# Windowed and global attention layers with gated MLPs and half-step residuals

A Trainium2 kernel in raw Bass, and a series of changes to it. Each change is traced through the code, then its result is given.

Each engine runs its own queue through the same `program`: `local_slot` steps 128-row tiles through windowed attention, `mlp_slot` steps groups of four tiles through the gated MLP, and `global_slot` does the global attention between the second and third of four layers. For a tile, TensorE projects queries and keys into PSUM banks 0 and 1, ScalarE squares them into `sq`, and VectorE forms the rotary products in `qk_cos` and `qk_sin` and sums the squares into `ssq`. GpSimd floors `ssq` into `ssq_floor`, raises it to the power -0.5 into `rnorm` and adds the two products; `norms` on VectorE scales the sum for the transposes that follow. PSUM banks and single buffers such as `ssq_floor` are reused from tile to tile. Each queue starts its instructions in order; every other order comes from semaphores, and most thresholds in the windowed attention count increments per tile, built from `t.n` and `before`.

## The inputs

The reference program's inputs, by name, type and shape:

~~~text
L0_attn_x: float32 [8, 1024, 128]
L0_attn_Wq: float32 [128, 128]
L0_attn_bq: float32 [128]
L0_attn_Wk: float32 [128, 128]
L0_attn_bk: float32 [128]
L0_attn_Wv: float32 [128, 128]
L0_attn_bv: float32 [128]
L0_attn_Wo: float32 [128, 128]
L0_attn_bo: float32 [128]
L0_ffn_wqkv: float32 [2, 128, 1536]
L0_ffn_q_scale: float32 [2, 64]
L0_ffn_k_scale: float32 [2, 64]
L0_ffn_wo: float32 [2, 512, 128]
L0_ffn_ln_g: float32 [2, 128]
L0_ffn_ln_b: float32 [2, 128]
L0_ffn_w1: float32 [2, 128, 682]
L0_ffn_b1: float32 [2, 682]
L0_ffn_w2: float32 [2, 341, 128]
L0_ffn_b2: float32 [2, 128]
~~~

## The kernel

This version passes the check below. Parts that the changes do not touch are left out, as marked.

~~~python
from contextlib import ExitStack
import numpy as np
import concourse.bass as bass
from concourse import mybir
F32 = mybir.dt.float32
BF16 = mybir.dt.bfloat16
ACT = mybir.ActivationFunctionType
ALU = mybir.AluOpType
AX_X = mybir.AxisListType.X
P = 128
HEADS, DH, WIN = 8, 64, 64
INNER = HEADS * DH
HALF = P // 2
DEPTH = 2
LAYERS = 2 * DEPTH
HID = int(P * 4 * 2 / 3)
HID_CHUNKS = [(c, min(P, HID - c)) for c in range(0, HID, P)]
GROUP = 4
GCOLS = GROUP * P
QK_SCALE = 8.0
MASKED = -1e30
HD1 = DH + 1
BANK = 512
KT = WIN + P
VU = P + 3
# ... lines 26 to 39 left out
def window_masks():
    i = np.arange(P)[:, None] % WIN
    j = np.arange(P)[None, :]
    open_ = (j >= i) & (j <= i + WIN)
    first = open_ & (j >= WIN)
    return np.stack([np.tile(np.where(m, 0.0, MASKED), (1, 4)) for m in (first, open_)]).astype(np.float32)
class Tile:
    def __init__(self, L, row, n, m):
        self.L, self.row, self.n, self.m = L, row, n, m
class Group:
    def __init__(self, L, row, n, pairs, i):
        self.L, self.row, self.n, self.pairs, self.i = L, row, n, pairs, i
class Query:
    def __init__(self, k, n, m, par):
        self.k, self.n, self.m, self.par = k, n, m, par
def wait(engine, semaphore, value):
    if value > 0:
        engine.wait_ge(semaphore, value)
def before(t, k, times=1):
    return times * (t.n + 1 - k)
def macaron(nc, x_in, wq_in, bq_in, wk_in, bk_in, wv_in, bv_in, wo_att_in, bo_in,
            wqkv_in, qs_in, ks_in, wo_in, lng_in, lnb_in, w1_in, b1_in, w2_in, b2_in,
            rot_in, mask_in, id_in, out):
    B, N, D = x_in.shape
    MT = N // P
    NT = B * MT
    NG = NT // GROUP
    NP = NG // 2
    NC = len(HID_CHUNKS)
# ... lines 69 to 71 left out
    with ExitStack() as ctx:
        sb = lambda n, s, dt=F32: ctx.enter_context(nc.sbuf_tensor(n, s, dt))
        sem = lambda n: ctx.enter_context(nc.semaphore(n))
        X = sb("X", [P, NT, D])
        Y = sb("Y", [P, NT, D])
# ... lines 77 to 79 left out
        psum = ctx.enter_context(nc.psum_tensor("psum", [P, 8 * BANK], F32))
        def bank(i, lo=0, hi=BANK, rows=slice(0, P)):
            return psum[rows, i * BANK + lo:i * BANK + hi]
        wqkv = sb("wqkv", [P, 3 * INNER])
# ... lines 84 to 178 left out
        def tile_at(L, row):
            return Tile(L, row, L * NT + row, row % MT) if 0 <= row < NT else None
        def group_at(L, row):
            return Group(L, row, L * NG + row, L * NP + row // 2, row % 2) if 0 <= row < NG else None
        def query_at(k):
            return Query(k, k // MT, k % MT, k // MT % 2) if 0 <= k < NT else None
        def over(L):
            return L % DEPTH < DEPTH - 1
        def fills(L, g):
            return over(L) and g - NG >= -4
        def program(local_slot, mlp_slot, global_slot):
            for L in range(LAYERS):
                for s in range(-4 if L == 0 else 0, NT + 2):
                    local_slot(L, s)
                for g in range(1, NG):
                    mlp_slot(L, g)
                if L == DEPTH - 1:
                    for k in range(-1, NT + 3):
                        global_slot(k)
        def early_tile(k):
            return k - NT - 3
        PIECES = [[("x", 0)], [("x", 1)], [("p", 0)], [("p", 1)], [("o", 0)], [("o", 1)], [("o", 2)], []]
        FIRST = {NG - 6: [("w", 0)], NG - 5: [("w", 1)], NG - 4: [("x", 0), ("x", 1)], NG - 3: [("p", 0), ("p", 1)],
                 NG - 2: [("o", 0), ("o", 1)], NG - 1: [("o", 2)]}
        VALUES = [range(0, 3), range(3, 6), range(6, MT)]
        def first_pieces(L, g):
            return FIRST.get(g, []) if L == DEPTH - 1 else []
        def next_pieces(k):
            return [(k // MT + 1,) + piece for piece in PIECES[k % MT]] if 0 <= k < NT - MT else []
        def piece_bank(n):
            return 7 if n else 0
        def two_pairs_from(L):
            return NG - 4 if over(L) else NG - 6 if L < LAYERS - 1 else NG
        def pair(L, g, c):
            k = 3 * (g - two_pairs_from(L)) + c
            if k >= 0:
                return ((2, 3), (4, 5))[k % 2], 3 if k < 2 else 2
            if g == 0:
                return ((0, 1), (4, 6), (0, 1))[c], None
            return ((2, 3), (4, 5), (0, 1))[c], 3
        def x_bank(t):
            return 4 if t.row >= 5 else 1 if t.L else 6
        def v_bank(t):
            return 0 if t.L and t.row < 3 else 5
        def qT_bank(t):
            return 1 if t.L and t.row < 2 else 5
        def norm_units(L, s):
            lo = 2 * (s + 4) + 6
            if L % DEPTH:
                return None
            if s < 0:
                return range(lo, lo + 2)
            return range(s + 14, s + 15) if 0 <= s and s + 14 < NT else None
        block = ctx.enter_context(nc.Block())
        @block.sync
        def _(sp):
            def load_rows(b):
                sp.dma_start(X[:, b * MT:(b + 1) * MT, :], x_rows[b]).then_inc(loaded[b], 16)
            def load_scales(L):
                i = L % DEPTH
                wait(sp, tables_ready, 4 * L)
                sp.dma_start(qks[:, 0, :], qs_in[i:i + 1, :].partition_broadcast(P)).then_inc(scales_in, 16)
                sp.dma_start(qks[:, 1, :], ks_in[i:i + 1, :].partition_broadcast(P)).then_inc(scales_in, 16)
            def load_projections(L):
                i = L % DEPTH
                wait(sp, v_psum, NT * L)
                sp.dma_start(wqkv[:], wqkv_in[i]).then_inc(wa_in, 16)
                wait(sp, attn_ready, NT * L)
                sp.dma_start(wo[:], wo_in[i].rearrange("(c p) n -> p c n", p=P)).then_inc(wa_in, 16)
# ... lines 248 to 259 left out
            def load_output(L):
                i = L % DEPTH
                wait(sp, mlp_ready, NG * L)
                for c, (lo, size) in enumerate(HID_CHUNKS):
                    sp.dma_start(w2[0:size, c, :], w2_in[i, lo:lo + size, :]).then_inc(w2_in_sem, 16)
                sp.dma_start(w2[size:size + 1, c, :], b2_in[i:i + 1, :]).then_inc(w2_in_sem, 16)
            def load_tokens(L, p):
# ... lines 267 to 276 left out
            def load_global():
                sp.wait_ge(pv_ready, NT * DEPTH)
                for i, t in enumerate((wq_in, wk_in, wv_in, wo_att_in)):
                    sp.dma_start(w_att[:, i, :], t).then_inc(w_in, 16)
                for i, t in enumerate((bq_in, bk_in, bv_in)):
                    sp.dma_start(bias[:, i:i + 1], t.rearrange("(p o) -> p o", o=1)).then_inc(w_in, 16)
                sp.dma_start(bo, bo_in.rearrange("(o p) -> o p", o=1)).then_inc(w_in, 16)
            def store(b):
                sp.wait_ge(half_ready, NG + 2 * (b + 1))
                sp.dma_start(out_rows[b], X[:, b * MT:(b + 1) * MT, :]).then_inc(stored, 16)
            def local_slot(L, s):
                if t := tile_at(L, s + 3):
                    wait(sp, v_ready, before(t, 0))
                    sp.dma_start(vprev[WIN:P, t.m % 4], v[0:WIN, t.m % 4]).then_inc(vprev_ready[t.m % 4], 16)
                    lo = v[WIN:P, (t.m - 1) % 4] if t.m else v[0:WIN, 0]
                    sp.dma_start(vprev[0:WIN, t.m % 4], lo).then_inc(vprev_ready[t.m % 4], 16)
                if s == 2:
                    load_output(L)
                if s in (NT - 16, NT - 12, NT - 8):
                    load_tokens(L, (s - NT + 16) // 4)
# ... lines 297 to 309 left out
            def global_slot(k):
                if early_tile(k) >= -4:
                    local_slot(DEPTH, early_tile(k))
            load_rows(0)
            sp.dma_start(ident[:], id_in).then_inc(ident_in, 16)
            sp.dma_start(rot[:], rot_in.rearrange("t (m p) d -> p t m d", p=P)).then_inc(consts_in, 16)
            load_scales(0)
            load_projections(0)
            load_rows(1)
            sp.dma_start(mask32, mask_in.rearrange("t p c -> p t c")).then_inc(consts_in, 16)
            load_gates(0)
            for b in range(2, B):
                load_rows(b)
            sp.wait_ge(consts_done, 3)
            program(local_slot, mlp_slot, global_slot)
            store(B - 1)
            sp.wait_ge(stored, 16 * B)
        @block.gpsimd
        def _(pool):
            def root(t):
                wait(pool, ssq_ready, before(t, 0))
                wait(pool, rnorm_ready, before(t, 1))
                nc.gpsimd.tensor_scalar(ssq_floor[:], ssq[:], 1e-24, None, ALU.max).then_inc(floor_ready, 1)
                pool.wait_ge(floor_ready, t.n + 1)
                wait(pool, qkr_ready, before(t, 1))
                nc.gpsimd.tensor_tensor(rnorm[:], ssq_floor[:], neg_half[:], ALU.pow).then_inc(rnorm_ready, 1)
            def total(t):
                wait(pool, rot_ready, before(t, 0, 4))
                both = qk_cos[:, t.m % 2, :]
                nc.gpsimd.tensor_tensor(both, both, qk_sin[:, t.m % 2, :], ALU.add).then_inc(sum_ready, 1)
            def deviation(L, p):
                pairs = L * NP + p
                wait(pool, eps_ready, pairs + 1)
                wait(pool, z_ready, 2 * GROUP * (pairs - 1))
                nc.gpsimd.tensor_tensor(rstd[:, pairs % 2, :], var_eps[:, pairs % 2, :], neg_half[:, 0:MT],
                                        ALU.pow).then_inc(rstd_ready, 1)
            def normalise(T, rows):
                n, q = len(rows), T % 8
                pool.wait_ge(ln_var, T + n)
                nc.gpsimd.tensor_scalar(ln_rstd[:, q:q + n], ln_moments[:, q:q + n, 1], 1e-5, None,
                                        ALU.add).then_inc(ln_eps, 1)
                units.append(T)
                pool.wait_ge(ln_eps, len(units))
                nc.gpsimd.tensor_tensor(ln_rstd[:, q:q + n], ln_rstd[:, q:q + n], neg_half[:, 0:n],
                                        ALU.pow).then_inc(ln_root, 1)
                pool.wait_ge(ln_root, len(units))
                for i, row in enumerate(rows):
                    nc.gpsimd.tensor_scalar(Y[:, row, :], X[:, row, :], ln_moments[:, q + i, 0:1],
                                            ln_rstd[:, q + i:q + i + 1], ALU.subtract, ALU.mult).then_inc(ln_ready, 1)
            units = []
            def local_slot(L, s):
# ... lines 361 to 369 left out
            def halves(L, g):
                if L == DEPTH - 1 and (t := group_at(L, g)):
                    normalise(NT + t.row * GROUP, range(t.row * GROUP, (t.row + 1) * GROUP))
            def mlp_slot(L, g):
                if fills(L, g):
                    local_slot(L + 1, g - NG)
                halves(L, g - 2)
                if g % 2 == 1 and (g + 3) // 2 < NP:
                    deviation(L, (g + 3) // 2)
            def global_slot(k):
                if k <= 0:
                    halves(DEPTH - 1, NG - 1 + k)
                if NT - 4 <= k < NT - 1:
                    lo = 2 * (k - NT + 4)
                    normalise(2 * NT + lo, range(lo, lo + 2))
                if early_tile(k) >= -4:
                    local_slot(DEPTH, early_tile(k))
            pool.wait_ge(consts_done, 2)
            for lo in (0, 2, 4):
                normalise(lo, range(lo, lo + 2))
            program(local_slot, mlp_slot, global_slot)
        @block.scalar
        def _(act):
            def exponents(t, i):
                act.wait_ge(max_ready, 2 * t.n + i + 1)
                wait(act, probsT_psum, before(t, 1, 2))
                if t.row == 0 and t.L == DEPTH:
                    act.wait_ge(out_psum, NT)
                for c in range(4 * i, 4 * i + 4):
                    last = nc.scalar.activation(probs[:, c * P:(c + 1) * P], bank(3 + i, (c % 4) * P, (c % 4 + 1) * P),
                                                ACT.Exp, bias=neg_max[:, c:c + 1])
                last.then_inc(probs_ready, 1)
            def squares(t, i):
                act.wait_ge(qk_psum, 2 * t.n + i + 1)
                wait(act, ssq_ready, before(t, 1))
                nc.scalar.activation(sq[:, i * INNER:(i + 1) * INNER], bank(i), ACT.Square).then_inc(sq_ready, 1)
            def tokens(t):
                wait(act, staged_T, before(t, 0))
                wait(act, v_psum, before(t, MT - 1))
                x = x_bank(t)
                nc.scalar.copy(hT[0:HALF, t.m * P:(t.m + 1) * P], bank(x, 0, P, slice(0, HALF))).then_inc(hT_ready, 1)
                nc.scalar.copy(hT[HALF:P, t.m * P + 1:(t.m + 1) * P + 1],
                               bank(x, 0, P, slice(HALF, P))).then_inc(hT_ready, 1)
            def outputs(t):
                wait(act, oT_psum, before(t, 0))
                wait(act, attn_ready, before(t, 1))
                nc.scalar.copy(oT, bank(5)).then_inc(oT_ready, 1)
            def values(t):
                wait(act, v_psum, before(t, 0))
                wait(act, pv_ready, before(t, 4))
                if u := tile_at(t.L, t.row - 3):
                    act.wait_ge(vprev_ready[u.m % 4], 32 * (u.n // 4 + 1))
                nc.scalar.copy(v[:, t.m % 4, :, 0:DH], heads(bank(v_bank(t)))).then_inc(v_ready, 1)
            def weights(t, i):
                cols = slice(i * BANK, (i + 1) * BANK)
                act.wait_ge(probsT_psum, 2 * t.n + i + 1)
                wait(act, pv_ready, before(t, 1))
                nc.scalar.copy(probsT[:, cols], bank(6 + i)).then_inc(probsT_ready, 1)
# ... lines 428 to 437 left out
            def normal(t):
                act.wait_ge(zT_psum, t.n + 1)
                wait(act, ag_psum, 3 * t.n)
                nc.scalar.copy(zT, bank(7 if t.row else 0)).then_inc(zT_ready, 1)
            def gated(t, c):
                size = HID_CHUNKS[c][1]
                act.wait_ge(ag_psum, 3 * t.n + c + 1)
                wait(act, hid_ready, 3 * t.n + c - 2)
                if c == 0:
                    act.wait_ge(b1_ready, 2 * t.L + 2)
                nc.scalar.activation(gate[c][0:size, :], bank(pair(t.L, t.row, c)[0][1], rows=slice(0, size)),
                                     ACT.Gelu, bias=b1g[0:size, 1, c:c + 1]).then_inc(gate_ready, 1)
# ... lines 450 to 552 left out
        def _(dve):
            def tables(L):
                dve.wait_ge(scales_in, 32 * (L + 1))
                for t in range(2):
                    nc.vector.tensor_tensor(cos[:, :, t, :], rot[:, t], qks[:, t:t + 1, :].to_broadcast([P, MT, DH]),
                                            ALU.mult).then_inc(tables_ready, 1)
                for e in range(2):
                    for t in range(2):
                        lo, other = e * (DH // 2), (1 - e) * (DH // 2)
                        ins = nc.vector.tensor_tensor(
                            sin[:, :, t, lo:lo + DH // 2], rot[:, 2 + t, :, lo:lo + DH // 2],
                            qks[:, t:t + 1, other:other + DH // 2].to_broadcast([P, MT, DH // 2]), ALU.mult)
                        if e == 1:
                            ins.then_inc(tables_ready, 1)
            def gate_weights(L):
                dve.wait_ge(w1_in_sem, 16 * 9 * (L + 1))
                wait(dve, ag_psum, 3 * NG * L)
                nc.vector.tensor_scalar(w1g[:], w1[:], lng[:, 0:1], None, ALU.mult).then_inc(w1g_ready, 1)
            def gate_biases(L):
                dve.wait_ge(b1_psum, L + 1)
                wait(dve, gate_ready, 3 * NG * L)
                pb = bank(7, 0, 6).rearrange("p (h c) -> p h c", h=2)
                nc.vector.tensor_tensor(b1g[:, :, 0:2], b1[:, :, 0:2], pb[:, :, 0:2], ALU.add).then_inc(b1_ready, 1)
                last = HID_CHUNKS[-1][1]
                nc.vector.tensor_tensor(b1g[0:last, :, 2:3], b1[0:last, :, 2:3], pb[0:last, :, 2:3],
                                        ALU.add).then_inc(b1_ready, 1)
            def sin_part(t, i):
                x, y = (a.rearrange("p (h e d) -> p h e d", h=HEADS, e=2)
                        for a in (bank(i), qk_sin[:, t.m % 2, i * INNER:(i + 1) * INNER]))
                part = sin[:, t.m, i, :].rearrange("p (e d) -> p e d", e=2)
                nc.vector.tensor_tensor(y, x[:, :, ::-1, :],
                                        part.unsqueeze(1).to_broadcast([P, HEADS, 2, DH // 2]),
                                        ALU.mult).then_inc(rot_ready, 1)
            def cos_part(t, i):
                nc.vector.tensor_tensor(heads(qk_cos[:, t.m % 2, i * INNER:(i + 1) * INNER]), heads(bank(i)),
                                        cos[:, t.m, i:i + 1, :].to_broadcast([P, HEADS, DH]),
                                        ALU.mult).then_inc(rot_ready, 1)
            def maxima(t):
                for i in range(2):
                    s = bank(3 + i).rearrange("p (h k) -> p h k", k=P)
                    wait(dve, scores_ready, before(t, 0))
                    wait(dve, probs_ready, before(t, 1, 2))
                    nc.vector.tensor_reduce(neg_max[:, 4 * i:4 * i + 4], s, AX_X, ALU.max,
                                            negate=True).then_inc(max_ready, 1)
            def sums(t):
                wait(dve, pv_ready, before(t, 0))
                wait(dve, o_ready, before(t, 1, 2))
                for i, bk in enumerate((7, 2)):
                    pv = bank(bk, 0, 4 * HD1).rearrange("p (h d) -> p h d", d=HD1)
                    nc.vector.reciprocal(rsum[:, 4 * i:4 * i + 4], pv[:, :, DH]).then_inc(rsum_ready, 1)
            def shares(t):
                dve.wait_ge(rsum_ready, 2 * t.n + 2)
                wait(dve, oT_psum, before(t, 1))
                for i, bk in enumerate((7, 2)):
                    pv = bank(bk, 0, 4 * HD1).rearrange("p (h d) -> p h d", d=HD1)
                    nc.vector.tensor_tensor(
                        heads(o)[:, 4 * i:4 * i + 4, :], pv[:, :, 0:DH],
                        rsum[:, 4 * i:4 * i + 4].unsqueeze(2).to_broadcast([P, 4, DH]),
                        ALU.mult).then_inc(o_ready, 1)
            def norms(t):
                wait(dve, rnorm_ready, before(t, 0))
                wait(dve, sum_ready, before(t, 0))
                wait(dve, qkT_psum, before(t, 1, 2))
                nc.vector.tensor_tensor(heads(qkr[:]), heads(qk_cos[:, t.m % 2, :]),
                                        rnorm[:].unsqueeze(2).to_broadcast([P, 16, DH]),
                                        ALU.mult).then_inc(qkr_ready, 1)
            def queries(t):
                dve.wait_ge(sq_ready, 2 * t.n + 1)
                wait(dve, sum_ready, before(t, 2))
                wait(dve, qkr_ready, before(t, 2))
                if t.row == 0:
                    dve.wait_ge(tables_ready, 4 * t.L + 4)
                    if t.L == DEPTH:
                        dve.wait_ge(g_scores, NT)
                sin_part(t, 0)
                cos_part(t, 0)
            def keys(t):
                dve.wait_ge(sq_ready, 2 * t.n + 2)
                cos_part(t, 1)
                wait(dve, floor_ready, before(t, 1))
                nc.vector.tensor_reduce(ssq[:], sq[:].rearrange("p (h d) -> p h d", d=DH), AX_X,
                                        ALU.add).then_inc(ssq_ready, 1)
                sin_part(t, 1)
            def add_heads(t):
                wait(dve, attn_ready, before(t, 0))
                nc.vector.tensor_tensor(Y[:, t.row, :], bank(3, 0, P), Y[:, t.row, :], ALU.add).then_inc(x1_ready, 1)
            def statistics(L, p):
                pairs = L * NP + p
                hp, q = h[:, pairs % 3], pairs % 2
                dve.wait_ge(h_in[pairs % 3], 48 * (pairs // 3 + 1))
                for m in range(MT):
                    nc.vector.bn_stats(stats[:, m, :], hp[:, m, :]).then_inc(stats_ready, 1)
                dve.wait_ge(stats_ready, MT * (pairs + 1))
                me, se, mo, so = (stats[:, :, i] for i in (1, 2, 4, 5))
                nc.vector.tensor_scalar(half_even[:], me, 0.5, None, ALU.mult).then_inc(var_ready, 1)
                nc.vector.tensor_tensor(spread[:], se, so, ALU.add).then_inc(var_ready, 1)
                dve.wait_ge(var_ready, 6 * pairs + 2)
                nc.vector.scalar_tensor_tensor(out=mean[:, q], in0=mo, scalar=0.5, in1=half_even[:],
                                               op0=ALU.mult, op1=ALU.add).then_inc(var_ready, 1)
                nc.vector.scalar_tensor_tensor(out=half_diff[:], in0=mo, scalar=-0.5, in1=half_even[:],
                                               op0=ALU.mult, op1=ALU.add).then_inc(var_ready, 1)
                nc.vector.tensor_scalar(spread_eps[:], spread[:], 1.0 / P, 1e-5, ALU.mult, ALU.add).then_inc(var_ready, 1)
                dve.wait_ge(var_ready, 6 * pairs + 5)
                nc.vector.tensor_tensor(half_diff_sq[:], half_diff[:], half_diff[:], ALU.mult).then_inc(var_ready, 1)
                dve.wait_ge(var_ready, 6 * pairs + 6)
                wait(dve, rstd_ready, pairs - 1)
                nc.vector.tensor_tensor(var_eps[:, q], half_diff_sq[:], spread_eps[:], ALU.add).then_inc(eps_ready, 1)
            def centre(t):
                dve.wait_ge(rstd_ready, t.pairs + 1)
                wait(dve, zT_psum, t.n - 1)
                for k in range(GROUP):
                    m = t.i * GROUP + k
                    nc.vector.tensor_scalar(z[:, t.i, k, :], h[:, t.pairs % 3, m, :], mean[:, t.pairs % 2, m:m + 1],
                                            rstd[:, t.pairs % 2, m:m + 1], ALU.subtract, ALU.mult).then_inc(z_ready, 1)
            def product(t, c):
                size = HID_CHUNKS[c][1]
                dve.wait_ge(gate_ready, 3 * t.n + c + 1)
                wait(dve, mlp_ready, t.n - 1)
                nc.vector.scalar_tensor_tensor(
                    out=hid[c][0:size, t.i, :], in0=bank(pair(t.L, t.row, c)[0][0], rows=slice(0, size)),
                    scalar=b1g[0:size, 0, c:c + 1], in1=gate[c][0:size, :],
                    op0=ALU.add, op1=ALU.mult).then_inc(hid_ready, 1)
            def moments(T, rows):
                for i, row in enumerate(rows):
                    wait(dve, ln_var, T + i - 7)
                    nc.vector.bn_stats(ln_stats[:, (T + i) % 8, :], X[:, row, :]).then_inc(ln_stat, 1)
                for i, row in enumerate(rows):
                    dve.wait_ge(ln_stat, T + i + 1)
                    wait(dve, ln_ready, T + i - 7)
                    nc.vector.bn_aggr(ln_moments[:, (T + i) % 8, :], ln_stats[:, (T + i) % 8, :]).then_inc(ln_var, 1)
            def half_done(t):
                done = t.L // DEPTH * NG + t.row
                dve.wait_ge(y_ready, t.n + 1)
                xs, ys = (a[:, t.row * GROUP:(t.row + 1) * GROUP, :].rearrange("p m d -> p (m d)") for a in (X, Y))
                nc.vector.scalar_tensor_tensor(out=xs, in0=ys, scalar=0.5, in1=xs, op0=ALU.mult,
                                               op1=ALU.add).then_inc(half_ready, 1)
                if t.L < LAYERS - 1:
                    dve.wait_ge(half_ready, done + 1)
                    moments(NT + t.row * GROUP, range(t.row * GROUP, (t.row + 1) * GROUP))
            def residual(t):
                dve.wait_ge(mlp_ready, t.n + 1)
                y = Y[:, t.row * GROUP:(t.row + 1) * GROUP, :].rearrange("p m d -> p (m d)")
                nc.vector.tensor_tensor(y, bank(6), y, ALU.add).then_inc(y_ready, 1)
                if t.L % DEPTH == DEPTH - 1:
                    half_done(t)
# ... lines 698 to 764 left out
            def prepare(n, kind, i):
                par = n % 2
                if kind == "w" and i == 0:
                    dve.wait_ge(w_in, 16 * 8)
                    dve.wait_ge(pv_ready, NT * DEPTH)
                    dve.wait_ge(scores_ready, NT * DEPTH)
                    nc.vector.tensor_copy(bqv[:, 0, :], bias[:, 0:1].to_broadcast([P, P])).then_inc(wt_ready, 1)
                    nc.vector.tensor_copy(bqv[:, 1, :], bias[:, 2:3].to_broadcast([P, P])).then_inc(wt_ready, 1)
                    nc.vector.memset(vo[:, :, :, P:P + 1], 1.0).then_inc(ones_done, 1)
                    dve.wait_ge(wt_psum, 1)
                    nc.vector.tensor_copy(wt.rearrange("p i d -> p (i d)"), bank(0, 0, 3 * P)).then_inc(wt_ready, 1)
                elif kind == "w":
# ... lines 777 to 780 left out
                    for i, factor in enumerate((1.0, 0.5, -1.0)):
                        nc.vector.tensor_scalar(wvou[:, P + i:P + i + 1], bank(1, 2 * P + 1, 2 * P + 2), factor, None,
                                                ALU.mult).then_inc(fold_ready, 1)
                        nc.vector.tensor_scalar(uoff[:, i:i + 1], bank(1, 2 * P + 2, 2 * P + 3), factor, None,
                                                ALU.mult).then_inc(fold_ready, 1)
                    nc.vector.tensor_copy(bo_all[:], bank(1, 3 * P, 4 * P)).then_inc(fold_ready, 1)
                    dve.wait_ge(fold_ready, 10)
                elif kind == "p":
# ... lines 789 to 791 left out
                    nc.vector.tensor_scalar(g_qT[:, par, i * BANK:(i + 1) * BANK], bank(piece_bank(n)),
                                            qoff[:, 0:1], None, ALU.add).then_inc(proj_ready, 1)
                elif kind == "o":
                    ms = VALUES[i]
# ... lines 796 to 802 left out
            def global_slot(k):
                if k <= 0:
                    residual(group_at(DEPTH - 1, NG - 1 + k))
                if t := query_at(k - 3):
# ... lines 807 to 811 left out
                    nc.vector.scalar_tensor_tensor(out=g_out[:, q, :], in0=acc[:, 0:P], scalar=g_rsum[:, q:q + 1],
                                                   in1=bo_all[:], op0=ALU.mult, op1=ALU.add).then_inc(g_o, 1)
                if t := query_at(k):
                    q = t.m % 2
                    wait(dve, th_full_ready, t.k + 1)
                    nc.vector.scalar_tensor_tensor(out=th_full[:, q, :], in0=th_full[:, q, :], scalar=1.5,
                                                   in1=th_half[:, q, :], op0=ALU.mult, op1=ALU.add).then_inc(mix_ready, 1)
                if u := query_at(k - 3):
                    wait(dve, g_o, u.k + 1)
# ... lines 821 to 823 left out
                if t := query_at(k):
# ... lines 825 to 827 left out
                    nc.vector.scalar_tensor_tensor(out=theta[:, q, :], in0=bank(2 * q, 0, 2 * BANK),
                                                   scalar=shift[:, t.par, t.m, 2:3], in1=th_full[:, q, :],
                                                   op0=ALU.max, op1=ALU.add).then_inc(theta_ready, 1)
                    wait(dve, theta_ready, t.k + 1)
                    nc.vector.tensor_reduce(top[:, q:q + 1], theta[:, q, :], AX_X, ALU.max).then_inc(top_ready, 1)
                    wait(dve, top_ready, t.k + 1)
                    nc.vector.tensor_scalar(bias_top[:, q:q + 1], top[:, q:q + 1], -0.1, None,
                                            ALU.mult).then_inc(bias_ready, 1)
                for n, kind, i in next_pieces(k):
                    prepare(n, kind, i)
                if NT - 4 <= k < NT - 1:
                    lo = 2 * (k - NT + 4)
                    moments(2 * NT + lo, range(lo, lo + 2))
                if early_tile(k) >= -4:
                    local_slot(DEPTH, early_tile(k))
            nc.vector.memset(neg_half[:], -0.5).then_inc(consts_done, 1)
            nc.vector.memset(ones_row[:], 1.0).then_inc(consts_done, 1)
            dve.wait_ge(loaded[0], 16)
            for lo in (0, 2, 4):
                moments(lo, range(lo, lo + 2))
            nc.vector.memset(v[:, :, :, DH:HD1], 1.0).then_inc(consts_done, 1)
            nc.vector.memset(hT[HALF:P, 0:1], 0.0).then_inc(consts_done, 1)
            nc.vector.memset(h[0:1, :, 0, HALF:P], 0.0).then_inc(consts_done, 1)
# ... lines 851 to 862 left out
        def _(pe):
            def gate_offsets(L):
# ... lines 865 to 867 left out
                    pe.wait_ge(vo_ready, 3 * B)
                for half in range(2):
                    for c, (lo, size) in enumerate(HID_CHUNKS):
                        col = half * 3 + c
                        last = nc.tensor.matmul(bank(7, col, col + 1, slice(0, size)),
                                                w1[:, half * HID + lo:half * HID + lo + size], lnb[:, 0:1],
                                                start=True, stop=True)
                last.then_inc(b1_psum, 1)
            def gates(t, c):
                banks, lag = pair(t.L, t.row, c)
                lo, size = HID_CHUNKS[c]
                if c == 0:
                    pe.wait_ge(zT_ready, t.n + 1)
                if t.row == 0 and c == 0:
                    pe.wait_ge(w1g_ready, t.L + 1)
                    pe.wait_ge(rot_ready, 4 * NT * (t.L + 1))
                elif t.row == 0 and c == 1:
                    pe.wait_ge(probs_ready, 2 * NT * (t.L + 1))
                    pe.wait_ge(probsT_ready, 2 * NT * (t.L + 1) - 1)
                elif t.row == 0:
                    pe.wait_ge(hid_ready, 3 * t.n + 1)
                else:
                    pe.wait_ge(hid_ready, 3 * t.n + c + 1 - lag)
                if t.row == 1 and c == 0:
                    pe.wait_ge(x1_ready, NT * (t.L + 1))
                for half in range(2):
                    last = nc.tensor.matmul(bank(banks[half], rows=slice(0, size)),
                                            w1g[:, half * HID + lo:half * HID + lo + size], zT,
                                            start=True, stop=True)
                last.then_inc(ag_psum, 1)
            def normal_transpose(t):
# ... lines 899 to 908 left out
            def combine(t):
# ... lines 910 to 914 left out
                for k in range(GROUP):
                    for c, (lo, size) in enumerate(HID_CHUNKS):
                        rows = size if c < NC - 1 else size + 1
                        last = nc.tensor.matmul(bank(6, k * P, (k + 1) * P),
# ... lines 919 to 921 left out
            def scores(t):
# ... lines 923 to 933 left out
                for w in range(2):
                    for i in range(2):
                        rows, queries = slice(WIN * i, WIN * i + WIN), slice(WIN * w, WIN * w + WIN)
                        nc.tensor.matmul(bank(3 + i, rows=queries), windows16[rows, queries],
                                         mask[rows, 0 if w == 0 and t.m == 0 else 1, :],
                                         start=True, stop=False, skip_group_check=True)
                lo = 0 if t.m else WIN
                for hh in range(4):
                    for i in range(2):
                        rows = slice(DH * i, DH * i + DH)
                        q = qT[rows, t.m % 2, hh, :]
                        k = kT[rows, t.m % 4, hh, :]
                        nc.tensor.matmul(bank(3 + i, hh * P + lo, (hh + 1) * P, slice(0, WIN)), q[:, 0:WIN],
                                         k[:, lo:P], start=False, stop=True, skip_group_check=True)
                        last = nc.tensor.matmul(bank(3 + i, hh * P, (hh + 1) * P, slice(WIN, P)), q[:, WIN:P],
                                                k[:, WIN:KT], start=False, stop=True, skip_group_check=True)
                last.then_inc(scores_ready, 1)
            def tokens_transpose(t):
                if t.L % DEPTH == 0:
                    pe.wait_ge(ln_ready, 2 * NT * (t.L // DEPTH) + t.row + 1)
                else:
                    pe.wait_ge(y_ready, (t.L - 1) * NG + t.row // GROUP + 1)
                if x_bank(t) == 6:
                    wait(pe, hT_ready, before(t, 1, 2))
                elif x_bank(t) == 4:
                    wait(pe, probs_ready, 2 * (t.n - 4))
                elif u := tile_at(t.L, t.row - 3):
                    wait(pe, qT_ready, before(u, 0))
                elif t.row:
                    wait(pe, rot_ready, before(t, 1, 4))
                elif t.L == DEPTH:
                    pe.wait_ge(theta_ready, NT - 1)
                else:
                    wait(pe, hid_ready, 3 * (t.L * NG - 4))
                nc.tensor.transpose(bank(x_bank(t), 0, P), Y[:, t.row, :], ident[:]).then_inc(staged_T, 1)
            def heads_transpose(t):
                wait(pe, o_ready, before(t, 0, 2))
                if u := tile_at(t.L, t.row + 3):
                    wait(pe, qT_ready, before(u, 0))
                else:
                    wait(pe, oT_ready, before(t, 1))
                for c in range(INNER // P):
                    last = nc.tensor.transpose(bank(5, c * P, (c + 1) * P), o[:, c * P:(c + 1) * P], ident[:])
                last.then_inc(oT_psum, 1)
            def weigh_values(t):
                pe.wait_ge(vprev_ready[t.m % 4], 32 * (t.n // 4 + 1))
                wait(pe, o_ready, before(t, 1, 2))
                pe.wait_ge(probsT_ready, 2 * t.n + 2)
                for h in range(HEADS):
                    at_h = (h % 2) * BANK + (h // 2) * P
                    col = (h % 4) * HD1
                    bk = (7, 2)[h // 4]
                    nc.tensor.matmul(bank(bk, col, col + HD1, slice(WIN, P)),
                                     probsT[:, at_h + WIN:at_h + P], v[:, t.m % 4, h, :],
                                     start=True, stop=True)
                    last = nc.tensor.matmul(bank(bk, col, col + HD1, slice(0, WIN)),
                                            probsT[:, at_h:at_h + WIN], vprev[:, t.m % 4, h, :],
                                            start=True, stop=True)
                last.then_inc(pv_ready, 1)
            def project_qk(t, i):
                if t.row == 0 and i == 0:
                    pe.wait_ge(wa_in, 32 * (t.L + 1))
                wait(pe, hT_ready, before(t, 0, 2))
                if i == 1:
                    wait(pe, rot_ready, before(t, 1, 4))
                elif u := tile_at(t.L, t.row - 3):
                    wait(pe, kT_ready, before(u, 0, 2))
                elif t.row == 2 and t.L:
                    wait(pe, v_ready, t.n - 1)
                elif t.row == 0 and t.L == DEPTH:
                    pe.wait_ge(theta_ready, NT - 1)
                else:
                    wait(pe, rot_ready, before(t, 1, 4))
                nc.tensor.matmul(bank(i), hT[:, t.m * P:(t.m + 1) * P], wqkv[:, i * INNER:(i + 1) * INNER],
                                 start=True, stop=True).then_inc(qk_psum, 1)
            def project_v(t):
                if v_bank(t) == 0:
                    wait(pe, rot_ready, 4 * (t.n + 1) + 2)
                elif u := tile_at(t.L, t.row - 5):
                    wait(pe, oT_ready, before(u, 0))
                else:
                    wait(pe, v_ready, before(t, 1))
                    if u := tile_at(t.L, t.row - 2):
                        wait(pe, qT_ready, before(u, 0))
                nc.tensor.matmul(bank(v_bank(t)), hT[:, t.m * P:(t.m + 1) * P], wqkv[:, 2 * INNER:3 * INNER],
                                 start=True, stop=True).then_inc(v_psum, 1)
            def project_out(t):
                wait(pe, oT_ready, before(t, 0))
                if u := tile_at(t.L, t.row + 2):
                    pe.wait_ge(probs_ready, 2 * u.n + 1)
                else:
                    wait(pe, x1_ready, before(t, 1))
                for c in range(INNER // P):
                    last = nc.tensor.matmul(bank(3, 0, P), oT[:, c * P:(c + 1) * P], wo[:, c, :],
                                            start=(c == 0), stop=(c == INNER // P - 1))
                last.then_inc(attn_ready, 1)
# ... lines 1030 to 1035 left out
                    elif i == 0 and t.L:
                        wait(pe, y_ready, NG * t.L)
                    elif i == 0:
                        pe.wait_ge(hT_ready, before(tile_at(t.L, 4), 0, 2))
                    else:
                        pe.wait_ge(b1_ready, 2 * t.L + 2)
                elif i == 1:
                    wait(pe, o_ready, before(t, 1, 2))
                for c in range(4 * i, 4 * i + 4):
                    last = nc.tensor.transpose(bank(6 + i, (c % 4) * P, (c % 4 + 1) * P),
                                               probs[:, c * P:(c + 1) * P], ident[:])
                last.then_inc(probsT_psum, 1)
            def keys_transpose(t):
                wait(pe, qkr_ready, before(t, 0))
                if u := tile_at(t.L, t.row + 2):
                    pe.wait_ge(rot_ready, 4 * u.n + 2)
                else:
                    wait(pe, kT_ready, before(t, 1, 2))
                if t.row < 2 and t.L:
                    pe.wait_ge(v_ready, t.n + 2)
                for c in range(4):
                    last = nc.tensor.transpose(bank(0, c * P, (c + 1) * P),
                                               qkr[:, INNER + c * P:INNER + (c + 1) * P], ident[:])
                last.then_inc(qkT_psum, 1)
            def queries_transpose(t):
                if t.row < 2 and t.L:
                    pe.wait_ge(rot_ready, 4 * (t.n + 3))
                elif u := tile_at(t.L, t.row + 1):
                    wait(pe, v_ready, before(u, 0))
                else:
                    wait(pe, oT_ready, before(t, 4))
                for c in range(4):
                    last = nc.tensor.transpose(bank(qT_bank(t), c * P, (c + 1) * P),
                                               qkr[:, c * P:(c + 1) * P], ident[:])
                last.then_inc(qkT_psum, 1)
            def local_slot(L, s):
                tile = lambda d: tile_at(L, s + d)
                if s < 0:
                    if t := tile(4):
                        tokens_transpose(t)
                        project_qk(t, 0)
                        project_qk(t, 1)
# ... lines 1078 to 1132 left out
            def mlp_slot(L, g):
                t = group_at(L, g)
                new = tile_at(L + 1, g - NG + 4) if fills(L, g) else None
                pieces = first_pieces(L, g)
                gates(t, 0)
# ... lines 1138 to 1246 left out
_INS = ['L0_attn_x', 'L0_attn_Wq', 'L0_attn_bq', 'L0_attn_Wk', 'L0_attn_bk', 'L0_attn_Wv', 'L0_attn_bv',
        'L0_attn_Wo', 'L0_attn_bo', 'L0_ffn_wqkv', 'L0_ffn_q_scale', 'L0_ffn_k_scale', 'L0_ffn_wo',
        'L0_ffn_ln_g', 'L0_ffn_ln_b', 'L0_ffn_w1', 'L0_ffn_b1', 'L0_ffn_w2', 'L0_ffn_b2']
_TRANSPOSED = ('L0_attn_Wq', 'L0_attn_Wk', 'L0_attn_Wv', 'L0_attn_Wo')
def kernel(**inputs):
# ... lines 1252 to 1255 left out
    def declare(name, a):
        arrays[name] = a
        args.append(nc.dram_tensor(name, a.shape, mybir.dt.from_np(a.dtype), kind="ExternalInput").ap())
# ... lines 1259 to 1265 left out
    args.append(nc.dram_tensor("out_0", shape, F32, kind="ExternalOutput").ap())
# ... lines 1267 to 1270 left out
~~~

## The check

Each version is built for the chip and then run in the instruction-level simulator with its race detector on. The run must end, and the outputs must be finite and agree with the reference within bounds. A version can fail by a data race (a PSUM bank conflict among them), a semaphore race, a deadlock, NaN or inf, wrong values, a read of memory that it has not written, or a refusal by the build. The simulator fills memory that was never written with NaN and refuses most reads of bytes that still belong to an earlier tile.

## Change 1, to the kernel above

~~~diff
--- before.py
+++ after.py
@@ -327,14 +327,11 @@
         @block.gpsimd
         def _(pool):
             def root(t):
-                wait(pool, ssq_ready, before(t, 0))
-                wait(pool, rnorm_ready, before(t, 1))
-                nc.gpsimd.tensor_scalar(ssq_floor[:], ssq[:], 1e-24, None, ALU.max).then_inc(floor_ready, 1)
-                pool.wait_ge(floor_ready, t.n + 1)
+                wait(pool, floor_ready, before(t, 0))
                 wait(pool, qkr_ready, before(t, 1))
                 nc.gpsimd.tensor_tensor(rnorm[:], ssq_floor[:], neg_half[:], ALU.pow).then_inc(rnorm_ready, 1)
             def total(t):
-                wait(pool, rot_ready, before(t, 0, 4))
+                wait(pool, rot_ready, before(t, 0, 6))
                 both = qk_cos[:, t.m % 2, :]
                 nc.gpsimd.tensor_tensor(both, both, qk_sin[:, t.m % 2, :], ALU.add).then_inc(sum_ready, 1)
             def deviation(L, p):
@@ -579,10 +576,12 @@
             def sin_part(t, i):
                 x, y = (a.rearrange("p (h e d) -> p h e d", h=HEADS, e=2)
                         for a in (bank(i), qk_sin[:, t.m % 2, i * INNER:(i + 1) * INNER]))
-                part = sin[:, t.m, i, :].rearrange("p (e d) -> p e d", e=2)
-                nc.vector.tensor_tensor(y, x[:, :, ::-1, :],
-                                        part.unsqueeze(1).to_broadcast([P, HEADS, 2, DH // 2]),
-                                        ALU.mult).then_inc(rot_ready, 1)
+                for e in range(2):
+                    lo = e * (DH // 2)
+                    nc.vector.tensor_tensor(
+                        y[:, :, e, :], x[:, :, 1 - e, :],
+                        sin[:, t.m, i:i + 1, lo:lo + DH // 2].to_broadcast([P, HEADS, DH // 2]),
+                        ALU.mult).then_inc(rot_ready, 1)
             def cos_part(t, i):
                 nc.vector.tensor_tensor(heads(qk_cos[:, t.m % 2, i * INNER:(i + 1) * INNER]), heads(bank(i)),
                                         cos[:, t.m, i:i + 1, :].to_broadcast([P, HEADS, DH]),
@@ -633,6 +632,9 @@
                 nc.vector.tensor_reduce(ssq[:], sq[:].rearrange("p (h d) -> p h d", d=DH), AX_X,
                                         ALU.add).then_inc(ssq_ready, 1)
                 sin_part(t, 1)
+                wait(dve, ssq_ready, before(t, 0))
+                wait(dve, rnorm_ready, before(t, 1))
+                nc.vector.tensor_scalar_max(ssq_floor[:], ssq[:], 1e-24).then_inc(floor_ready, 1)
             def add_heads(t):
                 wait(dve, attn_ready, before(t, 0))
                 nc.vector.tensor_tensor(Y[:, t.row, :], bank(3, 0, P), Y[:, t.row, :], ALU.add).then_inc(x1_ready, 1)
@@ -880,7 +882,7 @@
                     pe.wait_ge(zT_ready, t.n + 1)
                 if t.row == 0 and c == 0:
                     pe.wait_ge(w1g_ready, t.L + 1)
-                    pe.wait_ge(rot_ready, 4 * NT * (t.L + 1))
+                    pe.wait_ge(rot_ready, 6 * NT * (t.L + 1))
                 elif t.row == 0 and c == 1:
                     pe.wait_ge(probs_ready, 2 * NT * (t.L + 1))
                     pe.wait_ge(probsT_ready, 2 * NT * (t.L + 1) - 1)
@@ -960,7 +962,7 @@
                 elif u := tile_at(t.L, t.row - 3):
                     wait(pe, qT_ready, before(u, 0))
                 elif t.row:
-                    wait(pe, rot_ready, before(t, 1, 4))
+                    wait(pe, rot_ready, before(t, 1, 6))
                 elif t.L == DEPTH:
                     pe.wait_ge(theta_ready, NT - 1)
                 else:
@@ -995,7 +997,7 @@
                     pe.wait_ge(wa_in, 32 * (t.L + 1))
                 wait(pe, hT_ready, before(t, 0, 2))
                 if i == 1:
-                    wait(pe, rot_ready, before(t, 1, 4))
+                    wait(pe, rot_ready, before(t, 1, 6))
                 elif u := tile_at(t.L, t.row - 3):
                     wait(pe, kT_ready, before(u, 0, 2))
                 elif t.row == 2 and t.L:
@@ -1003,12 +1005,12 @@
                 elif t.row == 0 and t.L == DEPTH:
                     pe.wait_ge(theta_ready, NT - 1)
                 else:
-                    wait(pe, rot_ready, before(t, 1, 4))
+                    wait(pe, rot_ready, before(t, 1, 6))
                 nc.tensor.matmul(bank(i), hT[:, t.m * P:(t.m + 1) * P], wqkv[:, i * INNER:(i + 1) * INNER],
                                  start=True, stop=True).then_inc(qk_psum, 1)
             def project_v(t):
                 if v_bank(t) == 0:
-                    wait(pe, rot_ready, 4 * (t.n + 1) + 2)
+                    wait(pe, rot_ready, 6 * (t.n + 1) + 3)
                 elif u := tile_at(t.L, t.row - 5):
                     wait(pe, oT_ready, before(u, 0))
                 else:
@@ -1048,7 +1050,7 @@
             def keys_transpose(t):
                 wait(pe, qkr_ready, before(t, 0))
                 if u := tile_at(t.L, t.row + 2):
-                    pe.wait_ge(rot_ready, 4 * u.n + 2)
+                    pe.wait_ge(rot_ready, 6 * u.n + 3)
                 else:
                     wait(pe, kT_ready, before(t, 1, 2))
                 if t.row < 2 and t.L:
@@ -1059,7 +1061,7 @@
                 last.then_inc(qkT_psum, 1)
             def queries_transpose(t):
                 if t.row < 2 and t.L:
-                    pe.wait_ge(rot_ready, 4 * (t.n + 3))
+                    pe.wait_ge(rot_ready, 6 * (t.n + 3))
                 elif u := tile_at(t.L, t.row + 1):
                     wait(pe, v_ready, before(u, 0))
                 else:
~~~

The change moves the floor of `ssq` from `root` into `keys`, splits each `sin_part` into two instructions that each increment `rot_ready`, and rescales the `rot_ready` waits shown. Two things are to be checked: whether every threshold on `rot_ready` names the same event under six increments per tile, and whether the `rnorm_ready` wait in `keys` protects `ssq_floor` without a circular wait with `root`.

`sin_part` now issues two products and `cos_part` one. `queries` supplies counts 1 to 3 of a tile, all on `bank(0)`, and `keys` counts 4 to 6, on `bank(1)`. Waits for whole tiles went from four to six per tile in `total`, `gates`, `tokens_transpose`, `project_qk` and `queries_transpose`. Waits for the `bank(0)` products of a tile went from `4 * u.n + 2` to `6 * u.n + 3`, and in `project_v` to `6 * (t.n + 1) + 3`. Each names the event it named. Half `e` still multiplies `x[:, :, 1 - e, :]` by half `e` of `sin`.

In `keys(t)`, `rnorm_ready` at `t.n` shows that the earlier tile's `ALU.pow` has read `ssq_floor`; only then is it overwritten. `root` waits for `floor_ready` at `t.n + 1` before reading. That earlier `ALU.pow` needs the floor of the preceding `keys` and `qkr_ready` at `t.n - 1`. `queries(t)`, which supplies the tile's first counts ahead of `keys(t)`, already waits for the same `qkr_ready` count, so that `norms` is queued earlier. In the kernel `keys(t)` already waited for the GpSimd floor of that same `root`, so GpSimd reaches it without `keys(t)`. No circle forms.

Verdict: it passes the check.

Result: the version passed the check.

## Change 2, on top of change 1

~~~diff
--- before.py
+++ after.py
@@ -1010,7 +1010,7 @@
                                  start=True, stop=True).then_inc(qk_psum, 1)
             def project_v(t):
                 if v_bank(t) == 0:
-                    wait(pe, rot_ready, 6 * (t.n + 1) + 3)
+                    wait(pe, rot_ready, 4 * (t.n + 1) + 2)
                 elif u := tile_at(t.L, t.row - 5):
                     wait(pe, oT_ready, before(u, 0))
                 else:
~~~

The change sets the `rot_ready` threshold in the bank 0 branch of `project_v` to `4 * (t.n + 1) + 2`, while each tile increments `rot_ready` six times. Two things are to be checked: whether `sin_part` and `cos_part` of the next tile have finished reading bank 0 before this matmul writes it, and whether `values` copies the result before bank 0 is written again.

Take `t` in row 0 of layer 1, where `v_bank(t)` is 0. The version it starts from awaited `6 * (t.n + 1) + 3`, the three bank 0 products of tile t+1, so `project_qk` of tile t+1 into `bank(0)` stands ahead of this matmul on the tensor queue. Its readers are `squares` on ScalarE, which waits for `qk_psum`, and then `sin_part` and `cos_part` behind `sq_ready`. That projection, in row 1, already waited for `rot_ready` at `6 * (t.n + 1)`. The new count `4 * (t.n + 1) + 2` is smaller, so this wait holds the matmul for none of tile t+1's readers. `project_v` can write bank 0 while `squares` reads it, before the vector products have begun. The Trainium skill's PSUM page says such accesses to one bank and quadrant collide, and the query projection can be lost as well.

`values` waits for `v_psum` at `t.n + 1`, copies bank 0 and raises `v_ready`. `project_qk` of row 2 waits for `v_ready` at its own `t.n - 1`, which covers that copy. This place holds, but the first does not.

Verdict: it fails with a data race.

Result: the version failed with a data race.

~~~text
PsumBankConflict: PSUM bank conflict (core 0): Activation READ(psum) and the earlier PE WRITE(psum) both use PSUM bank 0, partitions 0-31, and nothing orders them: the earlier instruction is PE instruction #4397 and engine Activation is only synchronized with PE instructions through #4389. Two engines may not access one 2048-byte PSUM bank within the same 32-partition quadrant at the same time, reads included and whether or not their bytes overlap (here partitions 0-127 on PE and 0-127 on Activation): the bank is one single-ported RAM per partition and the hardware does not arbitrate. On trn2 the NEFF runs to completion and NRT reports TRAINIUM_NC_ERROR_TYPE_PSUM_COLLISION (NRT_EXEC_COMPLETED_WITH_ERR, code 1004), a colliding read can return corrupted data and a colliding Activation or DVE write is mostly dropped; measured for every pairing of a PE write, an Activation read or write and a DVE read or write in one block, clean across quadrants and across banks. Order the two with a semaphore wait, or put them on different banks. (neuron-cc's scheduler fences such pairs, in a pass concourse does not run; Tile serializes the accesses to each PSUM bank.)
[cut]
~~~

## Change 3, on top of change 1

~~~diff
--- before.py
+++ after.py
@@ -1005,7 +1005,7 @@
                 elif t.row == 0 and t.L == DEPTH:
                     pe.wait_ge(theta_ready, NT - 1)
                 else:
-                    wait(pe, rot_ready, before(t, 1, 6))
+                    wait(pe, rot_ready, before(t, 1, 4))
                 nc.tensor.matmul(bank(i), hT[:, t.m * P:(t.m + 1) * P], wqkv[:, i * INNER:(i + 1) * INNER],
                                  start=True, stop=True).then_inc(qk_psum, 1)
             def project_v(t):
~~~

The change sets the `rot_ready` threshold in the last branch of `project_qk` to four per earlier tile, while each tile increments it six times. Two things are to be checked: whether `cos_part(t, 0)` of the previous tile has finished reading `bank(0)` before the matmul overwrites it in layer 0, and whether the same ordering holds for the first rows of later layers.

`queries` supplies counts 1 to 3 of each tile: two products of `sin_part(t, 0)`, then `cos_part(t, 0)`, all reading `bank(0)`. In layer 0, rows 1 and 2 reach the last branch with `i` equal to 0. Row 1 waits for 4, past the third count of tile 0, so its bank is free. Row 2 waits for 4 * 2 = 8: six counts of tile 0 and the two `sin_part(t, 0)` products of tile 1. `cos_part(t, 0)` of tile 1 is count 9. `project_qk` of row 1 into `bank(1)` waited only for 6, and `tokens_transpose` of row 2 waits for `ln_ready` and `hT_ready`. So the matmul of row 2 may write `bank(0)` while tile 1's `cos_part` reads it. TensorE and VectorE then meet in one PSUM bank, which the hardware does not arbitrate, and the queries can be lost.

In later layers row 1 is covered, since `tokens_transpose`, issued just ahead, waits for `before(t, 1, 6)`. Row 0 of layers 1 and 3 follows `gates` of group 0, which waited for `6 * NT * (t.L + 1)`. Layer 0 alone breaks.

Verdict: it fails with a data race.

Result: the version failed with a data race.

~~~text
PsumBankConflict: PSUM bank conflict (core 0): PE WRITE(psum) and the earlier DVE READ(psum) both use PSUM bank 0, partitions 0-31, and nothing orders them: the earlier instruction is DVE instruction #42 and engine PE is only synchronized with DVE instructions through #41. Two engines may not access one 2048-byte PSUM bank within the same 32-partition quadrant at the same time, reads included and whether or not their bytes overlap (here partitions 0-127 on DVE and 0-127 on PE): the bank is one single-ported RAM per partition and the hardware does not arbitrate. On trn2 the NEFF runs to completion and NRT reports TRAINIUM_NC_ERROR_TYPE_PSUM_COLLISION (NRT_EXEC_COMPLETED_WITH_ERR, code 1004), a colliding read can return corrupted data and a colliding Activation or DVE write is mostly dropped; measured for every pairing of a PE write, an Activation read or write and a DVE read or write in one block, clean across quadrants and across banks. Order the two with a semaphore wait, or put them on different banks. (neuron-cc's scheduler fences such pairs, in a pass concourse does not run; Tile serializes the accesses to each PSUM bank.)
[cut]
~~~
